# A change to a kernel

A Trainium2 kernel in raw Bass. Each change is traced through the code before it is run; then its result is given, and at the end why.

## The inputs

From the reference program:

~~~python
kernel_name = 'mk_decoder_preln_d2_seqx_r8_51af06'
~~~

The reference program's inputs, by name, type and shape:

~~~text
x: float32 [32, 128, 128]
ctx_1024: float32 [32, 128, 128]
itok_S_0_31: int32 [128]
L0_attn_W_DQ: float32 [64, 8]
L0_attn_W_UQ: float32 [8, 64]
L0_attn_W_DKV: float32 [128, 8]
L0_attn_W_UKV: float32 [16, 128]
L0_attn_W_QR: float32 [64, 8]
L0_attn_W_KR: float32 [64, 8]
L0_attn_W_O: float32 [8, 8]
L0_attn_q_norm_w: float32 [8]
L0_attn_k_norm_w: float32 [8]
L0_xattn_Wq: float32 [128, 128]
L0_xattn_Wkv: float32 [128, 16]
L0_xattn_Wc: float32 [128, 128]
L0_ffn_wf: float32 [128, 128]
L0_ffn_uf: float32 [128, 128]
L0_ffn_bf: float32 [128]
L0_ffn_wi: float32 [128, 128]
L0_ffn_ui: float32 [128, 128]
L0_ffn_bi: float32 [128]
L0_ffn_wc: float32 [128, 128]
L0_ffn_uc: float32 [128, 128]
L0_ffn_bc: float32 [128]
L0_ffn_wo: float32 [128, 128]
L0_ffn_uo: float32 [128, 128]
L0_ffn_bo: float32 [128]
L0_ffn_in_c: float32 [128]
L1_attn_Wq: float32 [128, 128]
L1_attn_bq: float32 [128]
L1_attn_Wk: float32 [128, 128]
L1_attn_bk: float32 [128]
L1_attn_Wv: float32 [128, 128]
L1_attn_bv: float32 [128]
L1_attn_Wp: float32 [128, 128]
L1_attn_bp: float32 [128]
L1_attn_Wo: float32 [128, 128]
L1_attn_bo: float32 [128]
L1_attn_u: float32 [1, 16, 1, 8]
L1_attn_v: float32 [1, 16, 1, 8]
L1_ffn_w_gate: float32 [16, 128]
L1_ffn_w1_e: float32 [16, 64, 128]
L1_ffn_w3_e: float32 [16, 64, 128]
L1_ffn_w2_e: float32 [16, 128, 64]
L1_ffn_w1_s: float32 [128, 128]
L1_ffn_w3_s: float32 [128, 128]
L1_ffn_w2_s: float32 [128, 128]
~~~

## The kernel

This version passes the check below. Parts that the changes do not touch are left out, as marked.

~~~python
from contextlib import ExitStack
import concourse.bass as bass
from concourse import mybir
F32 = mybir.dt.float32
BF16 = mybir.dt.bfloat16
I32 = mybir.dt.int32
ALU = mybir.AluOpType
ACT = mybir.ActivationFunctionType
AX = mybir.AxisListType
NB, S, D = 32, 128, 128
H, HD = 16, 8
R, PT = 4, 4
GW = 32
LN_EPS = 1e-5
# ... lines 15 to 17 left out
STACK, USED = 64, 48
# ... lines 19 to 23 left out
C_ID, C_CAUSAL, C_HEAD, C_REP, C_SIN = 0, 128, 256, 272, 400
C_TIE_G, C_TIE_E, C_PARTS = 528, 544, 800
C_END = 802
EX, FW = 16, 64
# ... lines 28 to 30 left out
def wait(eng, sem, count):
    if isinstance(count, int) and count <= 0:
        return
    eng.wait_ge(sem, count)
# ... lines 35 to 37 left out
def body_pairs(eng, body, tail=1):
# ... lines 39 to 46 left out
def body_quads(eng, body, tail=1):
# ... lines 48 to 64 left out
def decoder(nc, t, out):
    with ExitStack() as ctx:
        def sb(name, shape, dt=F32):
            return ctx.enter_context(nc.sbuf_tensor(name, shape, dt))
        def sems(prefix, names):
            return [ctx.enter_context(nc.semaphore(f"{prefix}_{n}")) for n in names.split()]
        X = sb("X", [S, NB, D])
        consts = sb("consts", [128, C_END])
        ident = consts[:, C_ID:C_ID + 128]
        identb = sb("identb", [128, 128], BF16)
        causal4 = sb("causal4", [128, PT, 128], BF16)
# ... lines 76 to 78 left out
        stats = sb("stats", [S, 6])
        meanvar = sb("meanvar", [S, 2])
        carrier = sb("carrier", [1, 1])
        vareps = sb("vareps", [S, 1])
        rstd = sb("rstd", [S, 1])
        minus_half = sb("minus_half", [S, 32])
        xn = sb("xn", [S, 1, D])
        xnT = sb("xnT", [D, S])
        squares = sb("squares", [S, 2 * H, HD])
# ... lines 88 to 92 left out
        kn2 = sb("kn2", [S, H, HD])
        qT = sb("qT", [128, 2, H // 2, S], BF16)
        kT = sb("kT", [128, 2, H // 2, S], BF16)
# ... lines 96 to 98 left out
        probs = sb("probs", [S, 2, PT, S])
        probsT = sb("probsT", [S, 2, PT, S])
# ... lines 101 to 117 left out
        stacks = sb("stacks", [S, 3, H, STACK], BF16)
        staged = sb("staged", [S, 3, H, HD])
        rest = sb("rest", [S, H, HD])
        KEYS = 192
        ctxT = sb("ctxT", [D, NB, S])
        w_qx = sb("w_qx", [D, D])
        w_kv = sb("w_kv", [D, 2 * HD])
        w_kvx = sb("w_kvx", [D, 2, STACK // HD, HD])
        w_cx = sb("w_cx", [D, D])
# ... lines 127 to 130 left out
        key_rest = sb("key_rest", [128, KEYS])
        kstack = sb("kstack", [128, 4, KEYS], BF16)
        v8 = sb("v8", [S, 4, 3, GW])
        wx = sb("wx", [D, 4, D])
        uc = sb("uc", [D, 4, D])
# ... lines 136 to 138 left out
        bias3_top = sb("bias3_top", [3, 3, D], BF16)
        bias3_rest = sb("bias3_rest", [3, 3, D])
        bias3_parts = sb("bias3_parts", [128, 3, D], BF16)
        part_marks = sb("part_marks", [3, 2])
# ... lines 143 to 150 stand in the diff
        wqkv = sb("wqkv", [D, 3, D])
        w_p = sb("w_p", [D, D])
        w_o1 = sb("w_o1", [D, D])
        bias_rows = sb("bias_rows", [S, 7, D])
# ... lines 155 to 158 left out
        pos_rows = sb("pos_rows", [S, 2, H, S + 1])
        pos_score = sb("pos_score", [S, 2, H, S])
        summed = sb("summed", [S, 2, PT, S])
        topmost = sb("topmost", [S, 2, PT])
# ... lines 163 to 175 stand in the diff
        shiftedT = seqT[:, 16:24, :].rearrange("k a s -> k (a s)").bitcast(BF16).rearrange("k (a t s) -> k a t s", a=2, t=H // 2)
        w_gate = sb("w_gate", [D, EX])
# ... lines 178 to 184 stand in the diff
        top = sb("top", [S, 4, 4, 2, 2])
        pair_hi, pair_lo = top[:, :, :, 0, :], top[:, :, :, 1, :]
        best = sb("best", [S, 2, 4, 4])
        group_score = sb("group_score", [S, 4, 4])
# ... lines 189 to 192 left out
        scores_space = pos_score[:, :, :, :].rearrange("s a h k -> s (a h k)")
        expert_gt = scores_space[:, 0:1024].rearrange("s (k e f) -> s k e f", k=4, e=EX)
        expert_eq = scores_space[:, 1024:2048].rearrange("s (k e f) -> s k e f", k=4, e=EX)
        expert_rank = sb("expert_rank", [S, 4, EX])
        chosen = sb("chosen", [S, 4, EX])
        total = sb("total", [S, 4])
        combine = sb("combine", [S, 4, EX])
# ... lines 200 to 205 left out
        ld = Phase()
        [ld.x, ld.w, ld.c, ld.b, ld.g, ld.d, ld.e, ld.f] = sems("ld", "x w c b g d e f")
        k0 = Phase()
        [k0.zero, k0.ones, k0.half, k0.kvzero, k0.wqx, k0.cast, k0.qnws, k0.qkw, k0.fold, k0.carry, k0.mask] = sems(
            "k0", "zero ones half kvzero wqx cast qnws qkw fold carry mask")
        A = Phase()
        [A.proj, A.sq, A.ms, A.mse, A.rr, A.qn, A.qtop, A.kn1, A.kn2, A.kn, A.ktop, A.split, A.hs, A.v,
         A.qT_ps, A.qT, A.kT_ps, A.kT, A.s, A.mx, A.nm, A.again_ps, A.again, A.s2, A.p, A.o, A.on,
         A.x] = sems(
            "a", "proj sq ms mse rr qn qtop kn1 kn2 kn ktop split hs v qT_ps qT kT_ps kT s mx nm again_ps again s2 p o "
            "on x")
        norm = sems("norm", "stats aggr var rstd xn xnT_ps xnT")
        def share_norm(q, base):
# ... lines 219 to 221 left out
        way_back = sems("back", "oT oT_ps rec")
# ... lines 223 to 232 left out
        [B.proj, B.q, B.kv, B.split, B.ks, B.vT_ps, B.v, B.qT_ps, B.qT, B.s, B.mx, B.nm, B.again_ps, B.again,
         B.s2, B.s2b, B.p, B.pb, B.o, B.on, B.aT_ps, B.aT, B.y, B.x] = sems(
            "b", "proj q kv split ks vT_ps v qT_ps qT s mx nm again_ps again s2 s2b p pb o on aT_ps aT y "
# ... lines 236 to 243 left out
        probs_sum = probs
        C = Phase()
        [C.g, C.g2, C.f, C.c, C.keep, C.fresh, C.cell, C.zero_cell, C.scaled, C.padded, C.z, C.h, C.hT_ps, C.x] = sems(
            "c", "g g2 f c keep fresh cell zero_cell scaled padded z h hT_ps x")
# ... lines 248 to 252 left out
        P = Phase()
        [P.proj, P.q, P.split, P.v, P.bias, P.qT_ps, P.qT, P.kT_ps, P.kT,
         P.e, P.es, P.s, P.add, P.less, P.p, P.pT_ps, P.o, P.on, P.aT_ps, P.aT,
         P.y, P.x, P.bqs, P.zeroed, P.pos, P.shift, P.padded, P.parts] = sems(
            "d", "proj q split v bias qT_ps qT kT_ps kT e es s add less p pT_ps o "
            "on aT_ps aT y x bqs zeroed pos shift padded parts")
        P.skewed, P.placed = sems("d_skewed", "0 1 2 3"), sems("d_placed", "0 1 2 3")
# ... lines 260 to 265 left out
        P.weights, P.out_free, P.attn_free = P.p, P.on, P.aT_ps
        P.score_bank = quads[0:2]
        P.prob_bank, P.out_bank, P.ln_bank, P.pos_bank, P.head_bank = bank[2:4], bank[4], bank[5], bank[6], bank[7]
# ... lines 269 to 275 stand in the diff
        ORDER = [0, 1, 2, 3, 4, 5, 6, 7]
        BACK = [(4, 5), (5, 6), (6, 8), (0, 4)]
# ... lines 278 to 284 stand in the diff
            wait(dve, q.aggr, prev)
            for k in range(4):
                last = dve.bn_stats(stats4[:, k, :], X[:, at(4 * g + k), :])
            last.then_inc(q.stats, 1)
        def ln_group_second(dve, q, g, par):
            prev = g + q.base
            wait(dve, q.stats, prev + 1)
            wait(dve, q.xn, prev - 1)
            wait(dve, q.var, prev)
            dve.memset(carrier[0:1, :], 0.0)
            for k in range(4):
                last = dve.bn_aggr(meanvar4[:, par, k, :], stats4[:, k, :])
            last.then_inc(q.aggr, 1)
            wait(dve, q.aggr, prev + 1)
            wait(dve, q.rstd, prev - 1)
            dve.tensor_scalar(vareps4[:, at(4 * g, 4)].unsqueeze(2), meanvar4[:, par, :, 1:2], LN_EPS, None, ALU.add).then_inc(q.var, 1)
        def ln_group_stats(dve, q, g, par):
            ln_group_first(dve, q, g)
            ln_group_second(dve, q, g, par)
        def ln_group_rstd(pool, q, g):
            wait(pool, q.var, q.base + g + 1)
            wait(pool, q.xn, q.base + g - 1)
            pool.tensor_tensor(out=rstd4[:, at(4 * g, 4)], in0=vareps4[:, at(4 * g, 4)], in1=minus_half[:, 0:4], op=ALU.pow).then_inc(q.rstd, 1)
        def ln_group_apply(dve, q, g, par):
            wait(dve, q.rstd, q.base + g + 1)
            wait(dve, q.xnT_ps, q.base + g)
            for k in range(4):
                last = dve.tensor_scalar(xn4[:, k:k + 1, :], X[:, at(4 * g + k), :], meanvar4[:, par, k, 0:1], rstd4[:, at(4 * g + k)],
                                         ALU.subtract, ALU.mult)
# ... lines 314 to 355 stand in the diff
            wait(act, E.xnT_ps, E.base + g + 1)
            if g >= NB // 8:
                wait(act, P.s, (NB - 3 + g - NB // 8) * R)
            act.activation(seqT[:, 4 * slot:4 * slot + 4, :], E.ln_banks[g % 2].rearrange("d (b s) -> d b s", b=4), ACT.Copy).then_inc(E.xnT, 1)
        def turn_group(pe, q, n):
            wait(pe, q.xn, q.base + n + 1)
            wait(pe, q.xnT, q.base + n)
            for k in range(4):
                last = pe.transpose(q.ln_bank[:, k * S:(k + 1) * S], xn4[:, k, :], ident)
            last.then_inc(q.xnT_ps, 1)
        F = Phase()
        [F.cast, F.gate, F.scores, F.route, F.ties, F.split, F.cT_ps, F.cT, F.h1, F.h3, F.silu, F.gated, F.a,
         F.y, F.x, F.spread, F.zeroed] = sems(
            "f", "cast gate scores route ties split cT_ps cT h1 h3 silu gated a y x spread zeroed")
        share_norm(F, 3 * NB + NB // 2)
        F.h1_bank, F.h3_bank = bank[0:2], bank[2:4]
        F.combine_bank, F.y_bank, F.ln_bank, F.gate_bank = bank[4], bank[5], bank[6], bank[7]
# ... lines 373 to 377 left out
        [done.out] = sems("done", "out")
        block = ctx.enter_context(nc.Block())
        def ln_stats(dve, q, b, prev):
            prev = prev + q.base
            wait(dve, q.aggr, prev)
            dve.bn_stats(stats[:, :], X[:, at(b), :]).then_inc(q.stats, 1)
            wait(dve, q.stats, prev + 1)
            wait(dve, q.xn, prev)
            wait(dve, q.var, prev)
            dve.memset(carrier[0:1, :], 0.0)
            dve.bn_aggr(meanvar[:, :], stats[:, :]).then_inc(q.aggr, 1)
            wait(dve, q.aggr, prev + 1)
            wait(dve, q.rstd, prev)
            dve.tensor_scalar(vareps[:, :], meanvar[:, 1:2], LN_EPS, None, ALU.add).then_inc(q.var, 1)
        def turn_xn(pe, q, n, free, free_count):
            wait(pe, q.xn, q.base + n + 1)
            wait(pe, free, free_count)
            pe.transpose(q.ln_bank[:, 0:S], xn[:, 0, :], ident).then_inc(q.xnT_ps, 1)
        def save_xnT(act, q, n, dst, free, free_count):
            wait(act, q.xnT_ps, q.base + n + 1)
            wait(act, free, free_count)
            act.activation(dst, q.ln_bank[:, 0:S], ACT.Copy).then_inc(q.xnT, 1)
        def split_heads(pool, which, slots, sem, count, begin):
            src, stack = staged[:, which, :, :], stacks[:, which, :, :].rearrange("s h (t d) -> s h t d", d=HD)
            def part(i):
                first, n, step = slots[i]
# ... lines 404 to 416 left out
        def part_slots(which, slots, i):
            first, n, step = slots[i]
            return stacks[:, which, :, :].rearrange("s h (t d) -> s h t d", d=HD)[:, :, first:first + (n - 1) * step + 1:step, :]
        def first_part(act, which, slots, src, sem):
            n = slots[0][1]
            act.activation(part_slots(which, slots, 0), src.unsqueeze(2).broadcast_to([S, H, n, HD]), ACT.Copy).then_inc(sem, 1)
        def other_parts(dve, which, slots, sem, count):
# ... lines 424 to 427 left out
            dve.tensor_copy(part_slots(which, slots, 1), rest[:, :, :].unsqueeze(2).broadcast_to([S, H, n, HD])).then_inc(sem, 1)
# ... lines 429 to 431 left out
        def turn_stack(pe, q, which, sem, to=None):
# ... lines 433 to 446 left out
        def turn_attn(pe, q, n):
            wait(pe, q.on, n + 1)
            wait(pe, q.aT, n)
            pe.transpose(q.attn_space, attn[:, 0, :, :].rearrange("s h d -> s (h d)"), ident).then_inc(q.aT_ps, 1)
# ... lines 451 to 462 left out
        def ln_rstd(pool, q, n):
            wait(pool, q.var, q.base + n + 1)
            wait(pool, q.xn, q.base + n)
            pool.tensor_tensor(out=rstd[:, :], in0=vareps[:, :], in1=minus_half[:, 0:1], op=ALU.pow).then_inc(q.rstd, 1)
        def ln_apply(dve, q, b, n):
            wait(dve, q.rstd, q.base + n + 1)
            wait(dve, q.xnT_ps, q.base + n)
            dve.tensor_scalar(xn[:, :, :], X[:, at(b), :], meanvar[:, 0:1], rstd[:, 0:1],
                              ALU.subtract, ALU.mult).then_inc(q.xn, 1)
        def row_max(dve, q, n, r):
            wait(dve, q.summed, n * R + r + 1)
# ... lines 474 to 479 left out
            dve.tensor_reduce(out, scores, AX.X, ALU.max, negate=True).then_inc(q.mx, 1)
# ... lines 481 to 493 left out
        def save_probsT(dve, q, n, r):
            wait(dve, q.pT_ps, n * R + r + 1)
            wait(dve, q.o, n * R + r - 1)
            dve.tensor_copy(probsT[:, r % 2, :, :].rearrange("s p k -> s (p k)"), q.prob_bank[r % 2]).then_inc(q.pT, 1)
# ... lines 498 to 507 left out
        def save_outT(act, q, n):
            wait(act, q.o, (n + 1) * R)
            wait(act, q.oT_ps, q.first + n)
            act.activation(outT[:, :, :].rearrange("k r s -> k (r s)"), q.out_bank, ACT.Copy).then_inc(q.oT, 1)
        def turn_out(pe, q, n):
            wait(pe, q.oT, q.first + n + 1)
# ... lines 514 to 516 left out
        def normalise(dve, q, n, denominators=None):
            turned = q.out_bank.rearrange("s (h k) -> s h k", h=H)
            wait(dve, q.oT_ps, q.first + n + 1)
# ... lines 520 to 522 left out
            wait(dve, q.rec, q.first + n + 1)
# ... lines 524 to 539 left out
        LOADS_F = 9 * 16
        @block.sync
        def _(sp):
            sp.dma_start(consts[:, :], t["consts"]).then_inc(ld.c, 16)
            for dst, src in [(w_dq, t["L0_attn_W_DQ"]), (w_uqT, t["L0_attn_W_UQ"]),
# ... lines 545 to 549 left out
                sp.dma_start(dst[:, :], src).then_inc(ld.w, 16)
            for dst, src in [(w_qx[:, :], t["L0_xattn_Wq"]), (w_cx[:, :], t["L0_xattn_Wc"])]:
                sp.dma_start(dst, src).then_inc(ld.b, 16)
            sp.dma_start(w_kv[:, :], t["L0_xattn_Wkv"]).then_inc(ld.b, 16)
            sp.dma_start(ctxT[:, :, :], t["ctx_1024"]).then_inc(ld.b, 16)
            for i, name in enumerate(["wf", "wi", "wc", "wo"]):
                sp.dma_start(wx[:, i, :], t["L0_ffn_" + name]).then_inc(ld.g, 16)
            for i, name in enumerate(["uf", "ui", "uc", "uo"]):
                sp.dma_start(uc[:, i, :], t["L0_ffn_" + name]).then_inc(ld.g, 16)
            for i, name in enumerate(["bf", "bi", "bc", "bo"]):
                sp.dma_start(gate_bias[:, i:i + 1], t["L0_ffn_" + name].rearrange("(m a) -> m a", a=1)).then_inc(ld.g, 16)
            for i, name in enumerate(["bf", "bi", "bc"]):
                sp.dma_start(bias3[:, i, :], t["L0_ffn_" + name].partition_broadcast(3)).then_inc(ld.g, 16)
            sp.dma_start(cell0[:, :], t["L0_ffn_in_c"].rearrange("(m a) -> m a", a=1)).then_inc(ld.g, 16)
            for i, name in enumerate(["Wq", "Wk", "Wv"]):
                sp.dma_start(wqkv[:, i, :], t["L1_attn_" + name]).then_inc(ld.d, 16)
            sp.dma_start(w_p[:, :], t["L1_attn_Wp"]).then_inc(ld.d, 16)
            sp.dma_start(w_o1[:, :], t["L1_attn_Wo"]).then_inc(ld.d, 16)
            for i, name in enumerate(["bq", "u", "v", "bk", "bv", "bp", "bo"]):
# ... lines 569 to 571 left out
                sp.dma_start(bias_rows[:, i, :], row.partition_broadcast(S)).then_inc(ld.d, 16)
            sp.dma_start(itok[0:1, :], t["itok_S_0_31"].rearrange("(a s) -> a s", a=1)).then_inc(ld.e, 16)
            sp.dma_start(w_gate[:, :], t["L1_ffn_w_gate"]).then_inc(ld.f, 16)
            for dst, name in [(w_up1, "w1"), (w_up3, "w3")]:
                sp.dma_start(dst[:, 0:TILES - 1, :].rearrange("h t m -> h (t m)"),
                             t[f"L1_ffn_{name}_e"].rearrange("h e f -> h (e f)")).then_inc(ld.f, 16)
                sp.dma_start(dst[:, TILES - 1, :], t[f"L1_ffn_{name}_s"]).then_inc(ld.f, 16)
            pairs = t["L1_ffn_w2_e"].rearrange("f (t p) h -> p f t h", p=2)
            for p in range(2):
                sp.dma_start(w_down[p * FW:(p + 1) * FW, 0:TILES - 1, :], pairs[p]).then_inc(ld.f, 16)
            sp.dma_start(w_down[:, TILES - 1, :], t["L1_ffn_w2_s"]).then_inc(ld.f, 16)
            sp.wait_ge(ld.e, 16)
            sp.wait_ge(A.x, NB)
            for chunk in (2, 3):
# ... lines 586 to 595 stand in the diff
                sp.sem_inc(k0.carry, 1)
                wait(sp, P.placed[r], 16 * (n - 1))
                sp.sem_inc(k0.carry, 1)
                sp.dma_start(skew[par][heads].rearrange("h (i c) -> i h c", i=S), pos_rows[:, par, heads, :]).then_inc(P.skewed[r], 16)
            def read_shifted(n, par, r):
# ... lines 601 to 607 left out
                sp.dma_start(pos_score[:, par, heads, :], skew[par][heads, S:S * (S + 1)].rearrange("h (i j) -> i h j", i=S))\
# ... lines 609 to 618 left out
                write_rows(n, par, 2)
                read_shifted(n, par, 0)
                write_rows(n, par, 3)
                read_shifted(n, par, 1)
# ... lines 623 to 634 stand in the diff
                             y_chunk[i % 4]).then_inc(E.written[i % 4], 16)
            for written in E.written:
                sp.wait_ge(written, 16 * (NB + CHUNKS // 4))
            for i in range(4):
                first, last = BACK[i]
                sp.dma_start(yT[:, 4 * first:4 * last, :], y_rows[:, 4 * first:4 * last, :]).then_inc(E.back[i], 16)
            for g in range(NG):
                sp.wait_ge(F.x, g + 1)
                sp.dma_start(out[4 * g:4 * g + 4].rearrange("b s d -> s b d"), X[:, 4 * g:4 * g + 4, :]).then_inc(done.out, 16)
            sp.wait_ge(done.out, 16 * NG)
        @block.gpsimd
        def _(pool):
            pool.dma_start(X[:, :, :], t["x"].rearrange("b s d -> s b d")).then_inc(ld.x, 16)
            pool.memset(stacks[:, :, :, :], 0.0).then_inc(k0.zero, 1)
            pool.wait_ge(k0.zero, 1)
            pool.memset(stacks[:, KEY, :, MAX_SLOT:MAX_SLOT + 2], 1.0).then_inc(k0.zero, 1)
# ... lines 651 to 653 left out
            pool.memset(minus_half[:, :], -0.5).then_inc(k0.half, 1)
            pool.memset(w_kvx[:, :, :, :], 0.0).then_inc(k0.kvzero, 1)
# ... lines 656 to 662 left out
            pool.memset(pos_rows[:, :, :, 0:1], 0.0).then_inc(P.zeroed, 1)
            pool.wait_ge(k0.half, 1)
            def rms_rsqrt(n, par, i):
                wait(pool, A.mse, n + 1)
                wait(pool, A.qn if i == 0 else A.kn1, n - 1)
                pool.tensor_tensor(out=rr[:, par, i * H:(i + 1) * H], in0=ms_eps[:, i * H:(i + 1) * H],
                                   in1=minus_half[:, 0:H], op=ALU.pow).then_inc(A.rr, 1)
# ... lines 670 to 707 left out
            def cross_attention():
# ... lines 709 to 713 left out
                def key_top_2(n):
                    wait(pool, B.ks, 4 * n + 2)
                    pool.sem_inc(k0.carry, 1)
                    pool.tensor_copy(key_top[:, :], key_rest[:, :]).then_inc(B.ks, 1)
# ... lines 718 to 748 left out
                pool.memset(spreadb[:, :, :], 0.0).then_inc(F.zeroed, 1)
                pool.memset(parts3[:, :, :], 0.0).then_inc(F.zeroed, 1)
                body_quads(pool, body)
            cross_attention()
            def recurrence():
                pool.wait_ge(B.x, NB)
                ln_group_rstd(pool, C, 0)
                with pool.Fori(1, STEP_GROUPS) as g:
                    ln_group_rstd(pool, C, g)
            recurrence()
            def relative_attention():
                def output_bias(n):
                    wait(pool, P.xn, P.base + n + 1)
                    pool.tensor_tensor(out=X[:, at(n), :], in0=X[:, at(n), :], in1=bias_rows[:, 6:7, :], op=ALU.add)\
# ... lines 763 to 778 left out
                pool.wait_ge(ld.d, LOADS_D)
                pool.wait_ge(P.zeroed, 1)
# ... lines 781 to 787 left out
                ln_rstd(pool, P, 3)
                output_bias(3)
                body_pairs(pool, body, tail=2)
# ... lines 791 to 797 stand in the diff
            def experts():
                by_expert = [S, 4, EX, EX]
                lower_e = consts[:, C_TIE_E:C_TIE_E + EX * EX].rearrange("s (a e f) -> s a e f", a=1, e=EX)\
# ... lines 801 to 810 left out
                ln_group_rstd(pool, F, 0)
                ln_group_rstd(pool, F, 1)
                with pool.Fori(1, NG - 1) as g:
                    ln_group_rstd(pool, F, g + 1)
# ... lines 815 to 818 left out
        def _(dve):
            dve.wait_ge(ld.c, 16)
            dve.wait_ge(ld.w, LOADS)
            dve.tensor_copy(identb[:, :], ident).then_inc(k0.cast, 1)
            dve.tensor_copy(causal4[:, :, :], consts[:, C_CAUSAL:C_CAUSAL + S].unsqueeze(1).broadcast_to([S, PT, S])).then_inc(k0.cast, 1)
            dve.wait_ge(k0.mask, 1)
            dve.tensor_copy(causalT4[:, :, :], A.key_bank.bitcast(BF16)[:, 0:S].unsqueeze(1).broadcast_to([S, PT, S])).then_inc(k0.mask, 1)
# ... lines 826 to 840 left out
            def rms_sum(n):
                wait(dve, A.sq, n + 1)
                wait(dve, A.mse, n)
                dve.tensor_reduce(ms[:, :], squares[:, :, :], AX.X, ALU.add).then_inc(A.ms, 1)
# ... lines 845 to 847 left out
            def query(n, par, four):
# ... lines 849 to 851 left out
                dve.tensor_tensor(staged[:, par, :, :], projected[:, four, 0, :, :],
                                  rr[:, par, 0:H].unsqueeze(2).broadcast_to([S, H, HD]), ALU.mult).then_inc(A.qn, 1)
# ... lines 854 to 859 left out
            def key_1(n, par, four):
                wait(dve, A.rr, 2 * n + 2)
                wait(dve, A.kn2, n)
                dve.tensor_tensor(kn1[:, :, :], projected[:, four, 1, :, :],
                                  rr[:, par, H:2 * H].unsqueeze(2).broadcast_to([S, H, HD]), ALU.mult).then_inc(A.kn1, 1)
            def key_2(n):
                wait(dve, A.kn1, n + 1)
                wait(dve, A.kn, n)
                dve.tensor_tensor(kn2[:, :, :], kn1[:, :, :], qkw[:, :, :].broadcast_to([S, H, HD]), ALU.mult).then_inc(A.kn2, 1)
            def key_3(n, four):
                wait(dve, A.kn2, n + 1)
                wait(dve, A.ktop, n)
                dve.tensor_tensor(staged[:, KEY, :, :], kn2[:, :, :], projected[:, four, 2, :, :], ALU.add).then_inc(A.kn, 1)
            def largest(n, par, r):
# ... lines 874 to 876 left out
                first = head(r, 0)
                dve.tensor_reduce(rowmax[:, par, first:first + 2 * PT - 1:2], A.max_bank[r % 2].rearrange("s (p k) -> s p k", p=PT),
                                  AX.X, ALU.max, negate=True).then_inc(A.mx, 1)
            def place_max(n, par):
# ... lines 881 to 883 left out
                dve.tensor_copy(top, rowmax[:, par, :].unsqueeze(2)).then_inc(A.nm, 1)
                wait(dve, A.nm, 2 * n + 1)
                dve.tensor_tensor(low, rowmax[:, par, :].unsqueeze(2), top, ALU.subtract).then_inc(A.nm, 1)
# ... lines 887 to 912 left out
            dve.wait_ge(ld.x, 16)
# ... lines 914 to 1020 left out
            def recurrence():
                def cell(s):
                    wait(dve, C.f, s + 1)
                    dve.scalar_tensor_tensor(out=keep[:, :], in0=gates[:, 0, :], scalar=1.0, in1=cell2[:, :],
                                             op0=ALU.add, op1=ALU.mult).then_inc(C.keep, 1)
# ... lines 1026 to 1031 left out
                dve.wait_ge(ld.g, LOADS_C)
                dve.tensor_scalar(uc[:, 0:2, :], uc[:, 0:2, :], 0.25, None, ALU.mult).then_inc(C.scaled, 1)
                dve.tensor_scalar(uc[:, 2:4, :], uc[:, 2:4, :], 0.5, None, ALU.mult).then_inc(C.scaled, 1)
                dve.tensor_scalar(wx[:, 0:2, :], wx[:, 0:2, :], 0.5, None, ALU.mult).then_inc(C.scaled, 1)
                dve.memset(ones3[:, :], 1.0).then_inc(C.scaled, 1)
                dve.tensor_tensor(part_marks[:, 0:1], ident[0:3, 1:2], ident[0:3, 2:3], ALU.add).then_inc(C.scaled, 1)
                dve.tensor_scalar(bias3[:, 0:2, :], bias3[:, 0:2, :], 0.5, None, ALU.mult).then_inc(C.scaled, 1)
                dve.wait_ge(C.scaled, 6)
                dve.tensor_scalar(part_marks[:, 1:2], ident[0:3, 2:3], -1.0, None, ALU.mult).then_inc(C.scaled, 1)
# ... lines 1041 to 1077 left out
                dve.wait_ge(ld.d, LOADS_D)
# ... lines 1079 to 1090 left out
                dve.memset(stacks[:, Q, :, USED:USED + 3], 1.0).then_inc(P.bqs, 1)
# ... lines 1092 to 1097 left out
                dve.tensor_reduce(ms[:, 0:H], kn1[:, :, :], AX.X, ALU.add).then_inc(P.shift, 1)
# ... lines 1099 to 1106 left out
                for i in range(3):
                    dve.wait_ge(P.shift, 2 * (i + 1))
                    dve.tensor_copy(stacks[:, K, :, USED + i:USED + i + 1], ms[:, 0:H].unsqueeze(2)).then_inc(P.shift, 1)
                    if i < 2:
                        dve.wait_ge(P.shift, 2 * i + 3)
                        dve.tensor_tensor(ms[:, 0:H].unsqueeze(2), ms[:, 0:H].unsqueeze(2),
                                          stacks[:, K, :, USED + i:USED + i + 1], ALU.subtract).then_inc(P.shift, 1)
# ... lines 1114 to 1124 left out
                def residual_h(g, par):
                    wait(dve, C.hT_ps, g + 1)
                    dve.tensor_tensor(X[:, at(4 * g, 4), :], X[:, at(4 * g, 4), :],
# ... lines 1128 to 1130 left out
            def relative_attention():
# ... lines 1132 to 1138 left out
                def add_max(n, par, r):
# ... lines 1140 to 1144 left out
                    for p in range(PT):
                        last = dve.tensor_tensor_reduce(summed[:, r % 2, p, :], P.score_bank[r % 2][:, p, :], pos_score[:, par, r * PT + p, :],
                                                        1.0, -3.0e38, ALU.add, ALU.max, topmost[:, r % 2, p:p + 1])
                    last.then_inc(P.add, 1)
                def take_max(n, r):
                    wait(dve, P.add, n * R + r + 1)
                    dve.tensor_tensor(summed[:, r % 2, :, :], summed[:, r % 2, :, :],
                                      topmost[:, r % 2, :].unsqueeze(2).broadcast_to([S, PT, S]), ALU.subtract).then_inc(P.less, 1)
                def body(b, par, left):
                    later = not isinstance(b, int) or b > 0
                    take_max(b, 1)
                    if left >= 4:
# ... lines 1157 to 1168 stand in the diff
                    take_max(b, 2)
                    add_max(b, par, 3)
                    take_max(b, 3)
                    if left >= 1:
                        add_max(b + 1, 1 - par, 0)
# ... lines 1174 to 1187 stand in the diff
                norm(0)
                residual_h(2, 0)
                residual_h(3, 1)
                norm(1)
# ... lines 1192 to 1200 left out
                take_max(0, 0)
                add_max(0, 0, 1)
                body_pairs(dve, body, tail=2)
                normalise(dve, P, NB - 1)
# ... lines 1205 to 1214 stand in the diff
                    slot = in_group_slots(g)
                    dve.wait_ge(E.back[[0, 1, 2, 2, 3, 3, 3, 3][g]], 16 * (NB + 1))
                    dve.tensor_tensor(X[:, 4 * g:4 * g + 4, :], X[:, 4 * g:4 * g + 4, :], yT[:, 4 * slot:4 * slot + 4, :], ALU.add).then_inc(E.x, 1)
                return add_rows
            add_rows = position_weights()
            def experts():
# ... lines 1221 to 1232 left out
                by_expert = [S, 4, EX, EX]
                lower_e = consts[:, C_TIE_E:C_TIE_E + EX * EX].rearrange("s (a e f) -> s a e f", a=1, e=EX).broadcast_to(by_expert)
                lower_g = consts[:, C_TIE_G:C_TIE_G + 16].rearrange("s (a g h) -> s a g h", a=1, g=4).broadcast_to(by_group)
                allowed = group_rank[:, :, :].unsqueeze(3).broadcast_to(by_group)
                scores_g = scores4[:, :, :].rearrange("s k (g e) -> s k g e", g=4)
                flat = masked[:, :, :, :].rearrange("s k g e -> s k (g e)")
                part = [parts3[:, :, i * EX:(i + 1) * EX] for i in range(3)]
                ROUTE = [
# ... lines 1241 to 1247 left out
                    tt(group_gt[:, :, :, :], gscore.unsqueeze(2).broadcast_to(by_group), gscore.unsqueeze(3).broadcast_to(by_group), ALU.is_gt),
# ... lines 1249 to 1283 left out
                def tile(g, gpar, k):
# ... lines 1285 to 1288 left out
                    if k < TILES - 1:
# ... lines 1290 to 1292 left out
                        wait(dve, F.spread, routed + 1)
# ... lines 1294 to 1337 left out
        def _(act):
            def square_heads(n):
                wait(act, A.proj, n + 1)
                wait(act, A.ms, n)
                act.activation(squares[:, :, :].rearrange("s h d -> s (h d)"), A.proj_bank[:, 0:2 * D], ACT.Square).then_inc(A.sq, 1)
# ... lines 1343 to 1413 left out
            def cross_attention():
# ... lines 1415 to 1426 left out
                def save_v(n, four):
# ... lines 1428 to 1430 left out
                    for half in range(2):
                        rows = slice(half * STACK, (half + 1) * STACK)
# ... lines 1433 to 1656 left out
        def _(pe):
# ... lines 1658 to 1778 left out
            def cross_attention():
# ... lines 1780 to 1808 left out
                def score(n, par, four, r):
# ... lines 1810 to 1813 left out
                    for p in range(PT):
                        half = p % 2
                        rows = slice(half * STACK, half * STACK + USED)
# ... lines 1817 to 1819 left out
                def moving(par, r):
                    half, first = (r % 2) * STACK, head(r, 0) // 2
# ... lines 1822 to 1829 left out
                def score_sums(n, par, four, j):
                    wait(pe, B.pb, 2 * n + j)
                    pe.sem_inc(k0.carry, 1)
                    for half in range(2):
                        rows = slice(half * STACK, (half + 1) * STACK)
# ... lines 1835 to 1971 left out
            def relative_attention():
# ... lines 1973 to 1991 left out
                def position_free(n, r):
                    wait(pe, P.qT, n + 1)
                    wait(pe, P.es, n * R + r)
                def score_free(n, r):
                    if r == 0:
                        wait(pe, P.kT, n + 1)
# ... lines 1998 to 2073 left out
                pe.wait_ge(ld.d, LOADS_D)
# ... lines 2075 to 2115 left out
                turn_attn(pe, P, NB - 1)
                output(pe, P, NB - 1, w_o1[:, :])
            relative_attention()
            def position_weights():
# ... lines 2120 to 2129 stand in the diff
                        last = pe.matmul(E.y_bank[i % 2][a * NB:(a + 1) * NB, c * D:(c + 1) * D], seqT[:, :, 16 * chunk + j],
                                         matrix(chunk, j), start=True, stop=True)
                    last.then_inc(E.mm, 1)
                pe.wait_ge(E.xnT, E.base + NB // 4)
                pe.wait_ge(P.x, NB)
                for i, chunk in enumerate(ORDER):
                    multiply(i, chunk)
            position_weights()
            def experts():
                def gate(g, gpar):
                    wait(pe, F.xnT, F.base + g + 1)
                    wait(pe, F.cT, g)
                    for k in range(4):
                        last = pe.matmul(F.gate_bank[:, k * EX:(k + 1) * EX], xT[:, gpar, k, :], w_gate[:, :], start=True, stop=True)
# ... lines 2144 to 2159 left out
                def spread_weights(g, gpar, k):
# ... lines 2161 to 2163 left out
                    pe.matmul(F.combine_bank, spreadb[:, k, :], combineT[:, gpar, :, :].rearrange("e b s -> e (b s)"),
                              start=True, stop=True).then_inc(F.spread, 1)
# ... lines 2166 to 2198 left out
                pe.wait_ge(ld.f, LOADS_F)
                pe.wait_ge(F.cast, 1)
# ... lines 2201 to 2255 left out
~~~

## The check

Each version is built for the chip and then run in the instruction-level simulator with its race detector on. The run must end, and the outputs must be finite and agree with the reference within bounds. A version can fail by a data race, a semaphore race, a deadlock, NaN or inf, wrong values, a read of memory that it has not written, or a refusal by the build. The simulator fills memory that was never written with NaN and refuses most reads of bytes that still belong to an earlier tile.

## Change 1, to the kernel above

~~~diff
--- before.py
+++ after.py
@@ -143,8 +143,8 @@
         qkv_parts = sb("qkv_parts", [128, 3, D], BF16)
         ones3 = sb("ones3", [128, S], BF16)
         cell2 = sb("cell2", [D, S])
-        gates = sb("gates", [D, 3, S])
-        keep = sb("keep", [D, S])
+        gates_and_keep = sb("gates_and_keep", [D, 4, S])
+        gates, keep = gates_and_keep[:, 0:3, :], gates_and_keep[:, 3, :]
         fresh = sb("fresh", [D, S])
         seqT = sb("seqT", [D, NB, S])
         hidden = sb("hidden", [D, 2, 4, S])
@@ -163,13 +163,14 @@
         skew = [nc.dram_tensor(f"skew{i}", (H, S * (S + 1)), F32, kind="Internal").ap() for i in range(2)]
         stats4 = sb("stats4", [S, 4, 6])
         meanvar4 = sb("meanvar4", [S, 2, 4, 2])
+        meanvar8 = sb("meanvar8", [S, NB // 4, 4, 2])
         vareps4 = sb("vareps4", [S, NB])
         rstd4 = sb("rstd4", [S, NB])
         xn4 = sb("xn4", [S, 4, D])
         itok = sb("itok", [1, S], I32)
         yT = sb("yT", [D, NB, S])
         y_chunk = [hidden[:, 0, :, :], hidden[:, 1, :, :]] + [
-            qT[:, i, :, :].rearrange("k t s -> k (t s)").bitcast(F32).rearrange("k (c o) -> k c o", c=4) for i in range(2)]
+            kT[:, i, :, :].rearrange("k t s -> k (t s)").bitcast(F32).rearrange("k (c o) -> k c o", c=4) for i in range(2)]
         projected = yT[:, 0:16, :].rearrange("s (a w) (h d) -> s a w h d", a=4, h=H)
         causalT4 = yT[:, 16:18, :].rearrange("s a k -> s (a k)").bitcast(BF16).rearrange("s (p k) -> s p k", p=PT)
         keysT = seqT[:, 0:16, :].rearrange("k a s -> k (a s)").bitcast(BF16).rearrange("k (a t s) -> k a t s", a=4, t=H // 2)
@@ -178,7 +179,7 @@
         w_up1 = sb("w_up1", [D, TILES, 128])
         w_up3 = sb("w_up3", [D, TILES, 128])
         w_down = sb("w_down", [128, TILES, D])
-        spread = probs[0:3 * EX, :, :, :].rearrange("e a p k -> e (a p) k")
+        spread = summed[0:3 * EX, :, :, :].rearrange("e a p k -> e (a p) k")
         spreadb = sb("spreadb", [128, TILES - 1, 128], BF16)
         xT = summed[:, :, :, :]
         scores4 = sb("scores4", [S, 4, EX])
@@ -269,7 +270,7 @@
         P.shared_v, P.stacked = None, True
         P.attn_space, P.y_space = P.ln_bank[:, 128:128 + S], P.ln_bank[:, 256:256 + D]
         E = Phase()
-        [E.early, E.late5, E.late6, E.late7, E.mm, E.ev, E.x] = sems("e", "early late5 late6 late7 mm ev x")
+        [E.early, E.late6, E.late7, E.mm, E.ev, E.x] = sems("e", "early late6 late7 mm ev x")
         E.written = P.skewed
         E.back = P.placed
         CHUNKS = 8
@@ -278,7 +279,8 @@
         y_rows = nc.dram_tensor("y_rows", (S, NB, D), F32, kind="Internal").ap()
         share_norm(E, 3 * NB + NB // 4)
         E.ln_banks = [P.head_bank, P.pos_bank]
-        E.xn_spaces = [xn4, wx]
+        spare_stack = stacks[:, 0, :, :].rearrange("s h k -> s (h k)").bitcast(F32).rearrange("s (k d) -> s k d", k=4)
+        E.xn_spaces = [xn4, wx, uc, gates_and_keep, hidden[:, 0, :, :], hidden[:, 1, :, :], spare_stack, summed[:, 0, :, :]]
         E.y_bank = bank[0:2]
         def ln_group_first(dve, q, g):
             prev = g + q.base
@@ -314,42 +316,58 @@
             last.then_inc(q.xn, 1)
         def in_group_slots(g):
             return (g + NB // 8) % (NB // 4)
-        EARLY_CHUNKS = 5
+        EARLY = 103
         dead_rows = [wblk[:, :, :, :].rearrange("s a h d -> s (a h d)"), k3T[:, :, :].rearrange("s a k -> s (a k)"),
                      kstack[:, :, :].rearrange("s a k -> s (a k)").bitcast(F32), v8[:, :, :, :].rearrange("s a b g -> s (a b g)"),
-                     squares[:, :, :].rearrange("s h d -> s (h d)")]
-        dead_places = [rows[:, i * D:(i + 1) * D] for rows, n in zip(dead_rows, (4, 4, 3, 3, 2)) for i in range(n)]
+                     squares[:, :, :].rearrange("s h d -> s (h d)"), probs[:, :, :, :].rearrange("s a p k -> s (a p k)"),
+                     qT[:, :, :, :].rearrange("k a t s -> k (a t s)").bitcast(F32), kn2[:, :, :].rearrange("s h d -> s (h d)"),
+                     key_rest[:, :], w_qx[:, :], w_cx[:, :], causal4[:, :, :].rearrange("s p k -> s (p k)").bitcast(F32),
+                     w_kvx[:, :, :, :].rearrange("d a b h -> d (a b h)")]
+        dead_places = [rows[:, i * D:(i + 1) * D] for rows, n in zip(dead_rows, (4, 4, 3, 3, 2, 8, 8, 1, 1, 1, 1, 2, 1)) for i in range(n)]
         late_rows = pos_rows[:, :, :, :].rearrange("s a h k -> s (a h k)")
+        assert len(dead_places) == EARLY - 2 * NB
         def matrix(chunk, j):
-            if chunk < 2:
-                return ctxT[:, 16 * chunk + j, :]
-            if chunk < 4:
-                return yT[:, 16 * (chunk - 2) + j, :]
-            if chunk == 4:
-                return dead_places[j]
-            if chunk < 7:
-                first = (16 * (chunk - 5) + j) * D
-                return late_rows[:, first:first + D]
-            return pos_score[:, 0, j, :]
+            i = 16 * chunk + j
+            if i < NB:
+                return ctxT[:, i, :]
+            if i < 2 * NB:
+                return yT[:, i - NB, :]
+            if i < EARLY:
+                return dead_places[i - 2 * NB]
+            return late_rows[:, (i - EARLY) * D:(i - EARLY + 1) * D]
         def chosen_layer(eng, chunk, j):
             return eng.value_load(itok[0:1, 16 * chunk + j:16 * chunk + j + 1], min_val=0, max_val=NB - 1)
         def fetch(eng, chunk, j, layer, sem):
             eng.dma_start(matrix(chunk, j), t["ctx_1024"][:, at(layer), :].rearrange("d a o -> d (a o)")).then_inc(sem, 16)
         def stats_in_tail(dve, g):
+            n = E.base + g
             wait(dve, P.x, 4 * g + 4)
-            ln_group_stats(dve, E, g, g % 2)
+            wait(dve, E.aggr, n)
+            for k in range(4):
+                last = dve.bn_stats(stats4[:, k, :], X[:, 4 * g + k, :])
+            last.then_inc(E.stats, 1)
+            wait(dve, E.stats, n + 1)
+            wait(dve, E.var, n)
+            dve.memset(carrier[0:1, :], 0.0)
+            for k in range(4):
+                last = dve.bn_aggr(meanvar8[:, g, k, :], stats4[:, k, :])
+            last.then_inc(E.aggr, 1)
+            wait(dve, E.aggr, n + 1)
+            dve.tensor_scalar(vareps4[:, 4 * g:4 * g + 4].unsqueeze(2), meanvar8[:, g, :, 1:2], LN_EPS, None, ALU.add).then_inc(E.var, 1)
+        def rstd_in_tail(pool, g):
+            wait(pool, E.var, E.base + g + 1)
+            pool.tensor_tensor(out=rstd4[:, 4 * g:4 * g + 4], in0=vareps4[:, 4 * g:4 * g + 4], in1=minus_half[:, 0:4], op=ALU.pow).then_inc(E.rstd, 1)
         def apply_in_tail(eng, g):
             wait(eng, E.rstd, E.base + g + 1)
-            wait(eng, E.xnT_ps, E.base + g - 1)
             for k in range(4):
-                last = eng.tensor_scalar(E.xn_spaces[g % 2][:, k:k + 1, :], X[:, 4 * g + k:4 * g + k + 1, :], meanvar4[:, g % 2, k, 0:1],
+                last = eng.tensor_scalar(E.xn_spaces[g][:, k:k + 1, :], X[:, 4 * g + k:4 * g + k + 1, :], meanvar8[:, g, k, 0:1],
                                          rstd4[:, 4 * g + k:4 * g + k + 1], ALU.subtract, ALU.mult)
             last.then_inc(E.xn, 1)
         def turn_in_tail(pe, g):
             wait(pe, E.xn, E.base + g + 1)
             wait(pe, E.xnT, E.base + g - 1)
             for k in range(4):
-                last = pe.transpose(E.ln_banks[g % 2][:, k * S:(k + 1) * S], E.xn_spaces[g % 2][:, k, :], ident)
+                last = pe.transpose(E.ln_banks[g % 2][:, k * S:(k + 1) * S], E.xn_spaces[g][:, k, :], ident)
             last.then_inc(E.xnT_ps, 1)
         def save_in_tail(act, g):
             slot = in_group_slots(g)
@@ -586,10 +604,10 @@
                 for j in range(16):
                     fetch(sp, chunk, j, chosen_layer(sp, chunk, j), E.early)
             sp.wait_ge(B.x, NB)
-            for chunk in (4, 0, 1):
-                for j in range(16):
-                    fetch(sp, chunk, j, chosen_layer(sp, chunk, j), E.early)
             sp.dma_start(spread[:, :, :], t["spread"].rearrange("k (t m) -> k t m", t=TILES - 1)).then_inc(ld.f, 16)
+            for i in [*range(NB), *range(2 * NB, EARLY)]:
+                fetch(sp, i // 16, i % 16, chosen_layer(sp, i // 16, i % 16), E.early)
+            late_layers = {i: chosen_layer(sp, i // 16, i % 16) for i in range(EARLY, S)}
             def write_rows(n, par, r):
                 heads = slice(r * PT, (r + 1) * PT)
                 wait(sp, P.es, n * R + r + 1)
@@ -623,12 +641,8 @@
             body_quads(sp, shift_positions)
             read_shifted(NB - 1, 1, 2)
             read_shifted(NB - 1, 1, 3)
-            late = {5: E.late5, 6: E.late6, 7: E.late7}
-            for chunk in (5, 6, 7):
-                if chunk == 7:
-                    sp.wait_ge(P.add, (NB - 1) * R)
-                for j in range(16):
-                    fetch(sp, chunk, j, chosen_layer(sp, chunk, j), late[chunk])
+            for i in range(EARLY, S):
+                fetch(sp, i // 16, i % 16, late_layers[i], E.late6 if i < 7 * 16 else E.late7)
             for i, chunk in enumerate(ORDER):
                 sp.wait_ge(E.ev, i + 1)
                 sp.dma_start(y_rows[16 * chunk:16 * chunk + 16].rearrange("(c a) b o -> (a b) c o", a=4),
@@ -791,7 +805,7 @@
             relative_attention()
             def position_weights():
                 for g in range(NB // 4):
-                    ln_group_rstd(pool, E, g)
+                    rstd_in_tail(pool, g)
                     if g < NB // 4 - 1:
                         apply_in_tail(pool, g)
             position_weights()
@@ -1157,12 +1171,12 @@
                         ln_stats(dve, P, b + 4, b + 4)
                     if left == 3:
                         stats_in_tail(dve, 0)
+                        stats_in_tail(dve, 1)
                     if left == 2:
-                        stats_in_tail(dve, 1)
+                        stats_in_tail(dve, 2)
+                        stats_in_tail(dve, 3)
                     if left == 1:
-                        stats_in_tail(dve, 2)
-                    if left == 0:
-                        stats_in_tail(dve, 5)
+                        stats_in_tail(dve, 4)
                     if later:
                         normalise(dve, P, b - 1)
                     add_max(b, par, 2)
@@ -1174,14 +1188,15 @@
                         take_max(b + 1, 0)
                         add_max(b + 1, 1 - par, 1)
                     if left == 1:
-                        stats_in_tail(dve, 3)
-                        stats_in_tail(dve, 4)
-                    if left == 0:
+                        stats_in_tail(dve, 5)
                         stats_in_tail(dve, 6)
                     if later:
                         residual_y(dve, P, b - 1)
                     if left >= 4:
                         ln_apply(dve, P, b + 4, b + 4)
+                dve.wait_ge(ld.f, LOADS_F)
+                dve.wait_ge(F.zeroed, 2)
+                dve.tensor_copy(spreadb[0:3 * EX, :, :], spread[:, :, :]).then_inc(F.cast, 1)
                 residual_h(0, 0)
                 residual_h(1, 1)
                 dve.wait_ge(C.x, 1)
@@ -1205,10 +1220,6 @@
                 residual_y(dve, P, NB - 1)
             relative_attention()
             def position_weights():
-                dve.wait_ge(ld.e, 16)
-                dve.wait_ge(ld.f, LOADS_F)
-                dve.wait_ge(F.zeroed, 2)
-                dve.tensor_copy(spreadb[0:3 * EX, :, :], spread[:, :, :]).then_inc(F.cast, 1)
                 stats_in_tail(dve, NB // 4 - 1)
                 apply_in_tail(dve, NB // 4 - 1)
                 def add_rows(g):
@@ -2120,10 +2131,11 @@
                 for g in range(4, NB // 4):
                     turn_in_tail(pe, g)
                 def multiply(i, chunk):
-                    if chunk < EARLY_CHUNKS:
-                        wait(pe, E.early, 16 * 16 * EARLY_CHUNKS)
-                    else:
-                        wait(pe, [E.late5, E.late6, E.late7][chunk - EARLY_CHUNKS], 16 * 16)
+                    wait(pe, E.early, 16 * EARLY)
+                    if chunk == 6:
+                        wait(pe, E.late6, 16 * (7 * 16 - EARLY))
+                    if chunk == 7:
+                        wait(pe, E.late7, 16 * 16)
                     wait(pe, E.ev, i - 1)
                     for j in range(16):
                         a, c = j % 4, j // 4
~~~

### Trace

1. Hunks in order.
- `keep` and `gates` become views of `gates_and_keep` [D,4,S].
- `meanvar8` is new (256 B per partition).
- `y_chunk[2:4]` move from `qT` to `kT`.
- `spread` moves from `probs` to `summed`.
- `E.late5` is dropped.
- `E.xn_spaces` grows from two to eight entries.
- `dead_rows` grows and `matrix` is indexed flat with `EARLY = 103`.
- The tail norm helpers get fixed columns and fewer waits.
- SP loads `spread` first, then 71 fetches, and holds 25 layer values. The late fetches follow.
- Pool uses `rstd_in_tail`.
- DVE tail stats move earlier, and the `spreadb` copy moves before the residuals.
- PE waits change in `multiply`.

2. Sizes of the dead places. The list sums as 4+4+3+3+2+8+8+1+1+1+1+2+1 = 39, and 103-64 = 39, so the assert holds. In fp32 words, `kstack` is 4*192/2 = 384 (3 places), `v8` 384 (3), `squares` 256 (2), `probs` 1024 (8) and `qT` 2*8*128/2 = 1024 (8). `kn2` is 128, `key_rest` 192 (one 128 slice fits), `causal4` 512/2 = 256 (2) and `w_kvx` 2*8*8 = 128 (1). The late part needs 25*128 = 3200 of the 2*16*129 = 4128 words of `pos_rows`. Every slice is in bounds.

3. Fetch counts. Chunks 2 and 3 give 32 fetches on `E.early`. Then `range(NB)` gives 32 and `range(64, 103)` gives 39, a total of 103; PE waits for 16*103. Late: i = 103..111 is 9 fetches on `E.late6`, and the wait is 16*(112-103) = 144. i = 112..127 is 16 on `E.late7`, wait 256. Chunk 6 (96..111) straddles the boundary and has both waits. Every wait asks for the full total of its semaphore, so a partial DMA count cannot pass it.

4. Do late fetches overwrite `pos_rows` still being read? They follow `read_shifted(NB - 1, 1, 3)` on SP. The body of `read_shifted` is left out. Chunks 5 and 6 went into the same bytes at the same place before, covering 4096 words, and the new range of 3200 is a subset. The removed `wait_ge(P.add, (NB - 1) * R)` protected `pos_score`, which `matrix` no longer names.

5. `spread` in `summed`. SP waits `B.x >= NB` and then issues the DMA. `LOADS_F` is 9*16: `w_gate` 1, up weights 4, down pairs 2, shared down 1, spread 1, which is 9. DVE waits `ld.f` and `F.zeroed` 2 before the copy to `spreadb`; before the first `add_max` writes to `summed` it waits for `C.x`, which its own `residual_h` raises after the copy. Pool's zeroing precedes its cross-attention body, and SP's earlier waits need only A and B work, so no cycle appears. The removed `ld.e` wait on DVE has no visible DVE reader of `itok`. Any use of `summed` in the omitted setup lines is not visible.

6. Is `probs` dead during relative attention? The former `spread` sat in `probs[0:48]` from B's end until the copy after the last item, so no P writer touched those rows. All 128 partitions of a P write would have included them. This closes `probs`.

7. Are `qT`, `kn2`, `key_rest`, `w_qx`, `w_cx`, `w_kvx` and `causal4` dead? The visible `key_rest` reader is `key_top_2` in B. `w_qx`, `w_kvx` and `w_cx` are cross-attention weights, covered by `B.x`. The visible `kn2` uses are in A. P setup visibly uses `kn1`, which is not in the list. `keysT` serves P, as the `P.s` waits in the seqT save show. Whether P's queries live in `qT`, and whether P's PE scores add `causal4`, is decided by omitted lines. The printed lines show no P reader of either. `y_chunk` left `qT`, so evictions do not land on fetched matrices. `kT` is written only after `E.mm`, and `multiply` follows `P.x >= NB`, hence after every score on in-order PE.

8. Tail stats: can DVE wait on itself? `left = 31 - b`. At b = 28, `residual_y` has run for items 0..26, so P.x = 27; stats 0 and 1 need 4 and 8. At b = 29, P.x = 28; stats 2 and 3 need 12 and 16. At b = 30, P.x = 29; stats 4, 5 and 6 need 20, 24 and 28. Stats 7 needs 32, after `residual_y(NB-1)`. The order 0..7 matches n = 104..111. No hang.

9. Removed waits in the norm helpers. `wait E.aggr n` keeps `stats4` from being overwritten before the previous aggregate. `E.stats n+1` precedes bn_aggr and `E.aggr n+1` precedes the vareps write. `meanvar8[:, g]`, `vareps4` columns and `rstd4` columns are distinct per g, so the dropped `xn` and `rstd` waits guarded reuse that is gone. Pool's apply still waits `E.rstd`. F at base 112 waits `xnT_ps >= 112` before writing `xn4`, so all eight E turns are done.

10. `E.xn` has two incrementers, Pool for g = 0..6 and DVE for g = 7. DVE waits `E.rstd >= 112`. Pool issues that rstd after apply(6), and each Q7 core works in order, so all-core completion of rstd(7) follows that of apply(6). PE's wait for g = 6 cannot be met by DVE's increment.

11. New xn spaces. Each is 4*128 fp32; `spare_stack` is 16*64 bf16 = 512 fp32. `uc` and `gates_and_keep` have recurrence readers, finished before P's tail. `hidden` halves are read by PE in turns 4 and 5 before `multiply(0)`, and evictions into them follow `E.mm`. Pool operands are all SBUF.

12. `stacks[:, 0]` for g = 6: can PE still be transposing a stack there? Pool waits var(6), which DVE gives at left 1 after `add_max(b + 1, 1 - par, 0)`, i.e. a score of item 31. That score needs its query and key turns, earlier on PE. Ordered.

13. `summed[:, 0]` for g = 7: DVE first ran `normalise(dve, P, NB - 1)`, which waits `oT_ps`, which follows `save_outT` waiting all `P.o`, hence all exponentials. PE's reads of `summed`, which come before the exponentials, are finished.

14. `late_layers` keeps 25 loaded values live on SP across the loop. The Trainium skill does not say how many registers a sequencer has; this stays a build risk. The 256 B growth is small.

15. Forecast: counts, slices and tail ordering close. The riskiest new accesses are the fetches into `qT` and `causal4` during relative attention. The `B.x >= NB` wait closes earlier readers, and no printed line reads them later. A data race there, or register exhaustion, is the remaining doubt. A pass is expected.

Verdict before the run: it passes the check (chance of passing: 66 in 100).

### Result

The version passed the check. It also gave the right result on a Trainium2 chip.

## Why change 1 passed

A near version failed with a data race:

~~~text
RaceCondition: Single-core race (core 0)
WRITE(probsT) without proper synchronization with prior op READ(probsT) which is PE instruction #8685, but this WRITE is only synchronized with PE instructions through #8648.
Prior Instruction I-16137 :  PE Matmult wait:S[d_on]>=31 out=[dt.float32@psum_set+2048:[[4096, 32], [1, 128]]] in=[dt.float32@probsT_set:[[1024, 128], [1, 128]], dt.float32@values_set+1536:[[2048, 128], [1, 32]]] start_tensor_calc=True stop_tensor_calc=True tile_size=(128, 32) tile_position=(0, 0) 
[cut]
~~~

From that version to this one:

~~~diff
--- before.py
+++ after.py
@@ -280,5 +280,6 @@
         share_norm(E, 3 * NB + NB // 4)
         E.ln_banks = [P.head_bank, P.pos_bank]
-        E.xn_spaces = [xn4, wx, uc, gates_and_keep, hidden[:, 0, :, :], hidden[:, 1, :, :], probsT[:, 0, :, :], summed[:, 0, :, :]]
+        spare_stack = stacks[:, 0, :, :].rearrange("s h k -> s (h k)").bitcast(F32).rearrange("s (k d) -> s k d", k=4)
+        E.xn_spaces = [xn4, wx, uc, gates_and_keep, hidden[:, 0, :, :], hidden[:, 1, :, :], spare_stack, summed[:, 0, :, :]]
         E.y_bank = bank[0:2]
         def ln_group_first(dve, q, g):
~~~

The riskiest new access is group 6's normalised rows. Pool writes them in `apply_in_tail(pool, g)`, now with no `E.xnT_ps` wait. Pool waits only for `E.rstd`, which follows `E.var` of `stats_in_tail(dve, 6)`. At `left == 1` that call comes after `add_max(b + 1, 1 - par, 0)`, so a score of item 31 exists. PE issued that score behind `wait(pe, P.qT, n + 1)` and `wait(pe, P.kT, n + 1)`, so all of PE's stack transposes had finished (those of relative attention read only `stacks[:, Q]` and `stacks[:, K]`, slots 1 and 2), and `spare_stack` was free.

The near version put group 6 in `probsT[:, 0, :, :]`. The message names a PE read of `probsT_set` at offset 0 that waits `S[d_on]>=31`, and a write synchronised with PE only through #8648, while the read is #8685. The printed part of the message does not name the writer, but the one entry that differs is group 6's buffer, which Pool's group 6 apply writes. The read is likely item 31's output matmul. A score of item 31 proves nothing about its later output matmuls, which still read `probsT`.

`summed[:, 0, :, :]` for group 7 is safe because DVE applies it after `normalise(dve, P, NB - 1)`.

The deciding rule, that a reused buffer's last reader on another engine must lie behind the writer's wait, comes from the message and the code.

The trace in hindsight. The forecast was right, and step 12 covers the buffer that decided it: it asks whether PE can still be transposing a stack there and closes that with `add_max(b + 1, 1 - par, 0)`. The counts recompute: 32 + 32 + 39 = 103 fetches, 9 and 16 late ones, `LOADS_F` of 9, 25*128 = 3200 words, bases 104 and 112. Step 7 rested on left-out lines for P's use of `qT` and `causal4`, and inferred from the `P.s` wait in the `seqT` save that `keysT` serves P. Steps 4 and 5 also had unseen bodies. The pass settles for this program that the fetches into `qT` and `causal4` race with nothing and that 25 held layer values build; the chip result was right too.

To carry over. When a wait is dropped by giving each group its own borrowed buffer, find the last reader of each borrowed buffer and check that the writer's remaining waits lie behind that reader, not merely behind an earlier stage of the same item.
